# A change to a kernel

A Trainium2 kernel in raw Bass. Each change is traced through the code before it is run; then its result is given, and at the end why.

## The inputs

From the reference program:

~~~python
kernel_name = 'mk_seq_preln_d1_jaxref_r8_71c02e'
~~~

The reference program's inputs, by name, type and shape:

~~~text
L0_attn_x: float32 [2, 1024, 256]
L0_attn_q_kernel: float32 [256, 256]
L0_attn_k_kernel: float32 [256, 64]
L0_attn_v_kernel: float32 [256, 64]
L0_attn_out_kernel: float32 [256, 256]
L0_ffn_gate_w: float32 [60, 256]
L0_ffn_shared_gate_w: float32 [1, 256]
L0_ffn_w13: float32 [60, 352, 256]
L0_ffn_w2: float32 [60, 256, 176]
L0_ffn_se_gate_up_w: float32 [1408, 256]
L0_ffn_se_down_w: float32 [256, 704]
~~~

## The kernel

This version passes the check below. Parts that the changes do not touch are left out, as marked.

~~~python
import concourse.bass as bass
from concourse import mybir
from contextlib import ExitStack
def attention_moe_block(nc, x_in, wq_in, wk_in, wv_in, wo_in, gate_in, w13_in, w2_in,
                        sup_in, sdown_in, cos_in, sin_in, out):
    fp32 = mybir.dt.float32
    f32r = mybir.dt.float32r
    i32 = mybir.dt.int32
    u32 = mybir.dt.uint32
    ALU = mybir.AluOpType
    ACT = mybir.ActivationFunctionType
    X_AXIS = mybir.AxisListType.X
    P = 128
    TOK, C = x_in.shape
    KC = C // P
    NB = 2
    T = TOK // NB
    NT = TOK // P
    TB = T // P
    HD = 16
    NKV = wk_in.shape[1] // HD
    NH = wq_in.shape[1] // HD
    G = NH // NKV
    QC = 512
    NQC = T // QC
    TQ = QC // P
    KVC = NKV * HD
    QK = C + KVC
    NPAIR = NH // 2
    SLOTS = 4
    E = gate_in.shape[1] - 1
    TOPK = 4
    F2 = w13_in.shape[2] // KC
    F = F2 // 2
    FH = F // 2
    W13 = KC * F2
    WE = W13 + 2 * C
    BLK = P // 2
    NTILE = ((TOK * TOPK + (BLK - 1) * (E - 1)) // BLK + 1 + 1) // 2
    RING = 8
    RELAY = 2
    ROW = C + 1 + 2 * TOPK
    R_ID, R_W, R_E = C, C + 1, C + 1 + TOPK
    NACC = 3
    NXS = 12
    AHEAD = 3
    FS = sup_in.shape[1] // 2
    NFS = (FS + P - 1) // P
    HALVES = 2 * NKV * (T // P)
    STEPS = HALVES // 2
    NSB, NPB, LAG = 3, 6, 2
    def dram(name, shape, dt):
        return nc.dram_tensor(name, shape, dt, kind="Internal").ap()
    sorted_rows = dram("sorted_rows", (NTILE * P, ROW), fp32)
    acc = [dram(f"token_sum{a}", (TOK + P, C), fp32) for a in range(NACC)]
    x_tiles = x_in.rearrange("(t p) c -> p t c", p=P)
    out_tiles = out.rearrange("(t p) c -> p t c", p=P)
    ctx = ExitStack()
    with ctx:
        def keep(name, shape, dt=fp32):
            return ctx.enter_context(nc.sbuf_tensor(name, shape, dt))
        def sem(name):
            return ctx.enter_context(nc.semaphore(name))
        def sb(scope, name, shape, dt=fp32):
            return scope.enter_context(nc.sbuf_tensor(name, shape, dt))
        def ps(scope, name, cols):
            return scope.enter_context(nc.psum_tensor(name, [P, cols], fp32))
        xres = keep("xres", [P, NT, C])
        ident = keep("ident", [P, P])
        tri = keep("tri", [P, P], f32r)
        ones = keep("ones", [P, P], f32r)
        iota_e = keep("iota_e", [P, E])
        eps = keep("eps", [P, 2])
        init_row = keep("init_row", [P, ROW])
        token_id = keep("token_id", [P, NT], i32)
        iota_i = keep("iota_i", [P, E], i32)
        gw = keep("gw", [P, KC, E + 1])
        macc = keep("macc", [P, 2, E], f32r)
        lg = keep("lg", [P, NT, E + 1])
# ... lines 80 to 145 left out
        eid_b = sb(sm, "eid_b", [P, 2, P])
        expert_of = sb(sm, "expert_of", [P, NTILE])
        expert_i = sb(sm, "expert_i", [1, 2, NTILE], i32)
        slot_f = sb(sm, "slot_f", [P, NT, TOPK])
        slot = sb(sm, "slot", [P, NT * TOPK], i32)
# ... lines 151 to 169 left out
        sm7.close()
        fin = sb(sm6, "fin", [P, NACC, 2, TQ, C])
        rest = sb(sm6, "rest", [P, 4 * 2 * WE - NACC * 2 * TQ * C])
        xs = sb(sm6, "xs", [P, NXS, ROW])
        second_id = sb(sm6, "second_id", [BLK, NXS, 2])
        xsT = sb(sm6, "xsT", [P, 2, C])
        hg = sb(sm6, "hg", [P, 2, F])
        hh = sb(sm6, "hh", [P, 2, F])
        hT = sb(sm6, "hT", [FH, 2, 2 * P])
# ... lines 179 to 201 left out
        p_xs = [ps(sp6, f"p_xs{i}", 512) for i in range(2)]
        p_gu = [ps(sp6, f"p_gu{i}", 512) for i in range(2)]
        p_hT = [ps(sp6, f"p_hT{i}", 512) for i in range(2)]
        p_y = [ps(sp6, f"p_y{i}", 512) for i in range(2)]
# ... lines 206 to 251 left out
        mask_summed = sem("mask_summed")
        rank_ready = sem("rank_ready")
        xt2_ready = sem("xt2_ready")
        rows_copied = sem("rows_copied")
        x2T_copied = sem("x2T_copied")
        count_step = sem("count_step")
        totals_in_psum = sem("totals_in_psum")
        exp_in = sem("exp_in")
        exp_out = sem("exp_out")
        eid_ready = sem("eid_ready")
        eid_in_psum = sem("eid_in_psum")
        tables_ready = sem("tables_ready")
        base_ready = sem("base_ready")
        slot_sum = sem("slot_sum")
        slots_ready = sem("slots_ready")
        scattered = sem("scattered")
        sgu_in_psum = sem("sgu_in_psum")
        sup_high = sem("sup_high")
        sup_split = sem("sup_split")
        sdown_high = sem("sdown_high")
        sdown_split = sem("sdown_split")
        x2_high = sem("x2_high")
        x2_split = sem("x2_split")
        ssilu_ready = sem("ssilu_ready")
        h_high = sem("h_high")
        h_split = sem("h_split")
        sh_ready = sem("sh_ready")
        sdown_in_psum = sem("sdown_in_psum")
        shared_added = sem("shared_added")
        weights_slot = [sem(f"weights_slot{s}") for s in range(RING)]
        weights_arrived = sem("weights_arrived")
        w13_placed = sem("w13_placed")
        w2_placed = sem("w2_placed")
        xs_loaded = [sem(f"xs_loaded{s}") for s in range(4)]
        xsT_in_psum = sem("xsT_in_psum")
        xsT_ready = sem("xsT_ready")
        gu_in_psum = sem("gu_in_psum")
        silu_ready = sem("silu_ready")
        h_ready = sem("h_ready")
        hT_in_psum = sem("hT_in_psum")
        hT_ready = sem("hT_ready")
        tiles_done = sem("tiles_done")
        cw_ready = sem("cw_ready")
        y_ready = sem("y_ready")
        y_added = [sem(f"y_added{a}") for a in range(NACC)]
        acc_loaded = [sem(f"acc_loaded{c}") for c in range(NT // TQ)]
        acc_summed = sem("acc_summed")
        out_ready = sem("out_ready")
        out_stored = sem("out_stored")
        ROUNDS = NQC * NKV
        USTEPS = NQC * STEPS
        chain = [("encT", 0), ("encT", 1), ("proj", 0), ("proj", 1), ("x2T", 0), ("x2T", 1), ("route", 0), ("rank", 0)]
        behind = [0, 1, 2, 3, 10, 11, 15, 19]
        jobs = {u: [] for u in range(USTEPS + LAG + 2)}
        for r in range(ROUNDS):
            jobs[(r + 1) * TB + LAG].append(("turn", r, 0))
        for (kind, h), n in zip(chain, behind):
            jobs[NKV * TB + LAG + 2 + n].append((kind, 0, h))
        last_jobs = [(kind, 1, h) for kind, h in chain]
        NJOB = sum(map(len, jobs.values())) + len(last_jobs)
        jobs_before_last = NJOB - len(last_jobs)
        def bank_of(job):
            return p_o if job >= jobs_before_last and (job - jobs_before_last) % 2 else bench
        def two(ap):
            return ap[:, :, :].rearrange("p k (two f) -> p k two f", two=2)
        def block_cols(f):
            return slice(f * P, min(FS, (f + 1) * P))
        FS_LAST = FS - (NFS - 1) * P
        ENGINES = 4
        def stage_end(eng, n):
            eng.drain().then_inc(stage_done, 1)
            wait_apart(eng, stage_done, n * ENGINES)
        def wait_apart(eng, semaphore, count):
            if not isinstance(count, int):
                count = eng.to_reg(count)
                eng.wait_ge(consts_ready, 1)
            eng.wait_ge(semaphore, count)
        def adds_before(g, d, h):
            return g * (2 * NXS // NACC) + (2 * d + h) // NACC
        block = ctx.enter_context(nc.Block())
        @block.sync
        def _(sp):
# ... lines 334 to 342 left out
            sp.wait_ge(init_ready, 1)
            sp.dma_start(sorted_rows.rearrange("(t p) c -> p t c", p=P),
                         init_row[:, :].unsqueeze(1).to_broadcast([P, NTILE, ROW])).then_inc(sorted_init, 16)
            for a in range(NACC):
                sp.dma_start(acc[a].rearrange("(t p) c -> p t c", p=P),
                             init_row[:, 0:C].unsqueeze(1).to_broadcast([P, TOK // P + 1, C])).then_inc(sorted_init, 16)
            def load_expert(e, s):
                sp.dma_start(ring[:, s * WE:s * WE + W13],
                             w13_in[bass.ds(e, 1), :, :].rearrange("a p n -> p (a n)")).then_inc(weights_slot[s], 16)
                sp.dma_start(ring[0:FH, s * WE + W13:(s + 1) * WE],
                             w2_in[bass.ds(e, 1), :, :].rearrange("a p n -> p (a n)")).then_inc(weights_slot[s], 16)
            def relay(e, s):
                sp.wait_ge(weights_slot[s], (e // RING + 1) * 32 if isinstance(e, int) else (e // RING + 1) * 32)
                sp.sem_inc(weights_arrived, 1)
            sp.wait_ge(stage_done, 2 * NB * ENGINES)
            both = "(k p) (two f) -> p k two f"
            to, frm = sup[:, :, :].rearrange("p k (two f) -> p k two f", two=2), sup_in.rearrange(both, p=P, two=2)
            for cols, loaded in ((slice(0, 2 * P), sup_first_loaded), (slice(2 * P, FS), sup_loaded)):
                for k in range(KC):
                    sp.dma_start(to[:, k, :, cols], frm[:, k, :, cols]).then_inc(loaded, 16)
            last = FS - (NFS - 1) * P
            sp.dma_start(sdown[:, 0:NFS - 1, :],
# ... lines 365 to 371 left out
            def refill(e, s):
                free_at = sp.value_load(cnt_i[0:1, 3, bass.ds(e - RING, 1)], min_val=1, max_val=NTILE + 1)
                sp.wait_ge(tiles_done, free_at)
                load_expert(e, s)
                r = e - RELAY
                sp.wait_ge(weights_slot[(s - RELAY) % RING], ((r - (s - RELAY) % RING) // RING + 1) * 32
                           if isinstance(e, int) else rounds(r, (s - RELAY) % RING))
                sp.sem_inc(weights_arrived, 1)
            NR = (E - RING) // RING
            with sp.Fori(0, NR, 1) as j:
                for s in range(RING):
                    def rounds(r, slot_, j=j, s=s):
                        return (j + (2 if s >= RELAY else 1)) * 32
                    refill(j * RING + RING + s, s)
            for e in range(RING * (NR + 1), E):
                refill(e, e % RING)
            for e in range(E - RELAY, E):
                relay(e, e % RING)
            for a in range(NACC):
                sp.wait_ge(y_added[a], 16 * ((2 * NTILE - a + NACC - 1) // NACC))
            for c in range(NT // TQ):
                if c >= 2:
                    sp.wait_ge(acc_summed, (c - 1) * (NACC - 1))
                for a in range(NACC):
                    sp.dma_start(fin[:, a, c % 2, :, :],
                                 acc[a][c * QC:(c + 1) * QC, :].rearrange("(t p) c -> p t c", p=P))\
# ... lines 398 to 406 left out
        def _(pool):
# ... lines 408 to 436 left out
            with pool.Fori(0, NB, 1) as b:
# ... lines 438 to 450 left out
                for qc in range(NQC):
                    tile = b * TB + qc * TQ
                    wait_apart(pool, xn2_ready, tile + TQ)
                    nc.gpsimd.tensor_copy(rows[:, bass.ds(tile, TQ), 0:C], xn2[:, :, :]).then_inc(rows_copied, 1)
                    wait_apart(pool, xt2_ready, 2 * (2 * b + qc) + 2)
                    nc.gpsimd.tensor_copy(x2T[:, :, bass.ds(tile * P, QC)].rearrange("p k (q t) -> p q k t", t=P),
                                          xt2[:, :, :].rearrange("p h (q k t) -> p (h q) k t", q=2, k=KC))\
                        .then_inc(x2T_copied, 1)
                stage_end(pool, b * 2 + 2)
            pool.wait_ge(sorted_init, 16 * (1 + NACC))
            for t in range(NT):
                if t % TQ == 0:
                    pool.wait_ge(slots_ready, t // TQ + 1)
                for k in range(TOPK):
                    pool.indirect_dma_start(
                        sorted_rows, bass.IndirectOffsetOnAxis(ap=slot[:, t * TOPK + k:t * TOPK + k + 1], axis=0),
                        rows[:, t, :], None).then_inc(scattered, 16)
            stage_end(pool, 2 * NB + 1)
            def add_tile(g, d, reuse):
                i = g * NXS + d
                wait_apart(pool, y_ready, i + 1)
                for h in range(2):
                    ids = xs[0:BLK, d % NXS, R_ID:R_ID + 1] if h == 0 else second_id[:, d % NXS, 0:1]
                    a = (2 * d + h) % NACC
                    if reuse or 2 * d + h >= NACC:
                        wait_apart(pool, y_added[a], adds_before(g, d, h) * 16)
                    pool.indirect_dma_start(
                        acc[a], bass.IndirectOffsetOnAxis(ap=ids.bitcast(i32), axis=0),
                        ys[h * BLK:(h + 1) * BLK, d % NXS, :], None, compute_op=ALU.add).then_inc(y_added[a], 16)
            NG = NTILE // NXS
            for i in range(NXS):
                add_tile(0, i, False)
            with pool.Fori(1, NG, 1) as g:
                for d in range(NXS):
                    add_tile(g, d, True)
            for i in range(NG * NXS, NTILE):
                add_tile(i // NXS, i % NXS, True)
        @block.scalar
        def _(act):
            def copy(o, i_, **kw):
                return nc.scalar.activation(o, i_, ACT.Copy, **kw)
            def project_out(b, i):
                act.wait_ge(qkv_in_psum, b * TB + i + 1)
                pq = p_qkv[i % 2]
                nc.scalar.activation(sq_junk[:, 0:C], pq[:, 0:C], ACT.Square, scale=float(C) ** -0.5,
                                     accum_out=msq[:, i, 0:1]).then_inc(squares, 1)
                nc.scalar.activation(sq_junk[:, C:QK], pq[:, C:QK], ACT.Square, scale=float(KVC) ** -0.5,
                                     accum_out=msq[:, i, 1:2]).then_inc(squares, 1)
                copy(vext[:, i, :, 0:HD], pq[:, QK:QK + KVC].rearrange("p (h d) -> p h d", d=HD))
                copy(raw[:, i, :], pq[:, 0:QK]).then_inc(raw_ready, 1)
                act.wait_ge(squares, 2 * (b * TB + i) + 2)
# ... lines 502 to 504 left out
            with act.Fori(0, NB, 1) as b:
# ... lines 506 to 514 left out
                for i in range(TB):
                    for part in range(3):
# ... lines 517 to 519 left out
                        if part < 2:
                            last = copy(qst[:, 4 * part:4 * part + 4, cols], pst)
                        else:
                            copy(kst[0:64, 0, :, cols], pst[0:64])
                            last = copy(kst[64:128, 1, :, cols], pst[64:128])
# ... lines 525 to 533 left out
            def x2_high_part(c):
                if not isinstance(c, int) or c > 0:
                    act.wait_ge(sgu_in_psum, c * NFS)
                copy(x2h[:, :, :], x2T[:, :, bass.ds(c * QC, QC)]).then_inc(x2_high, 1)
            def shared_silu(c, f):
                n = c * NFS + f + 1
                pf = min(P, FS - f * P)
                act.wait_ge(sgu_in_psum, n)
                if f >= 2:
                    act.wait_ge(sh_ready, n - 2)
                nc.scalar.activation(sg[0:pf, f % 2, :], p_g[f % 2][0:pf, :], ACT.Silu).then_inc(ssilu_ready, 1)
            def h_high_part(c, f):
                pf = min(P, FS - f * P)
                act.wait_ge(sh_ready, c * NFS + f + 1)
                if isinstance(c, int) and c == f == 0:
                    act.wait_ge(sup_split, NFS)
                    act.wait_ge(sdown_split, 1)
                if f == 0 and (not isinstance(c, int) or c > 0):
                    act.wait_ge(sdown_in_psum, c * TQ)
                copy(shT_h[0:pf, f, :], sh[0:pf, f % 3, :]).then_inc(h_high, 1)
            def shared_chunk(c, last_one):
                for f in range(NFS):
                    shared_silu(c, f)
                    if f >= 1:
                        h_high_part(c, f - 1)
                h_high_part(c, NFS - 1)
                if not last_one:
                    x2_high_part(c + 1)
            act.wait_ge(exp_in, 1)
            nc.scalar.activation(ex[:, :, :], ex[:, :, :], ACT.Exp)
            nc.scalar.activation(top4[:, :, :], top4[:, :, :], ACT.Exp).then_inc(exp_out, 1)
            x2_high_part(0)
            act.wait_ge(sup_first_loaded, 16 * KC)
            for f in range(NFS):
                if f == 2:
                    act.wait_ge(sup_loaded, 16 * KC)
                blk = block_cols(f)
                copy(two(sup_h)[:, :, :, blk], two(sup)[:, :, :, blk]).then_inc(sup_high, 1)
            act.wait_ge(sdown_loaded, 32)
            copy(sdown_h[:, 0:NFS - 1, :], sdown[:, 0:NFS - 1, :])
            copy(sdown_h[0:FS_LAST, NFS - 1, :], sdown[0:FS_LAST, NFS - 1, :]).then_inc(sdown_high, 1)
            shared_chunk(0, False)
            with act.Fori(1, NT // TQ - 1, 1) as c:
                shared_chunk(c, False)
            shared_chunk(NT // TQ - 1, True)
            stage_end(act, 2 * NB + 1)
            def load_tile(i, d):
                act.dma_start(xs[:, d % NXS, :], sorted_rows[bass.ds(i * P, P), :]).then_inc(xs_loaded[d % 4], 16)
                act.dma_start(second_id[:, d % NXS, :],
                              sorted_rows[bass.ds(i * P + BLK, BLK), R_ID:R_ID + 2]).then_inc(xs_loaded[d % 4], 16)
            def tile(g, d, ahead, reuse_xs, first, place=True):
                i = g * NXS + d
                if place:
                    coming = experts(i + 1)
                act.wait_ge(gu_in_psum, i + 1)
                if reuse_xs:
                    for h in range(2):
                        back = d + AHEAD - NXS
                        act.wait_ge(y_added[(2 * back + h) % NACC], (adds_before(g, back, h) + 1) * 16)
                if ahead:
                    load_tile(i + AHEAD, (d + AHEAD) % NXS)
                if not first:
                    act.wait_ge(h_ready, i - 1)
                nc.scalar.activation(hg[:, d % 2, :], p_gu[d % 2][:, 0:F], ACT.Silu).then_inc(silu_ready, 1)
                if not (first and d == 0):
                    turn(i - 1, d - 1, first)
                if not first:
                    weigh(i - 2, d - 2)
                if place:
                    place_down(d + 1, *coming)
            def experts(i):
                e = [act.value_load(expert_i[0:1, h, bass.ds(i, 1)], min_val=0, max_val=E - 1) for h in range(2)]
                return act.snap(e[1] + 1), [act.snap((e_ % RING) * WE + W13) for e_ in e]
            def place_down(d, arrived, at):
                wait_apart(act, weights_arrived, arrived)
                for h in range(2):
                    last = copy(placed[0:FH, d % 4, h, W13:], ring[0:FH, bass.ds(at[h], 2 * C)])
                last.then_inc(w2_placed, 1)
            def turn(i, d, first):
                act.wait_ge(hT_in_psum, i + 1)
                if not first:
                    act.wait_ge(tiles_done, i - 1)
                copy(hT[:, d % 2, :], p_hT[d % 2][0:FH, 0:2 * P]).then_inc(hT_ready, 1)
            def weigh(i, d, reuse=True):
                act.wait_ge(tiles_done, i + 1)
                act.wait_ge(cw_ready, i + 1)
                copy(ys[:, d % NXS, :], p_y[d % 2][:, 0:C], scale=cw[:, d % NXS:d % NXS + 1]).then_inc(y_ready, 1)
            act.wait_ge(scattered, 16 * NT * TOPK)
            for i in range(AHEAD):
                load_tile(i, i)
            place_down(0, *experts(0))
            for i in range(NXS):
                tile(0, i, True, i + AHEAD >= NXS, i < 2)
            NG = NTILE // NXS
            with act.Fori(1, NG - 1, 1) as g:
                for d in range(NXS):
                    tile(g, d, True, True, False)
            for i in range((NG - 1) * NXS, NTILE):
                tile(i // NXS, i % NXS, i + AHEAD < NTILE, True, False, i + 1 < NTILE)
            turn(NTILE - 1, (NTILE - 1) % NXS, False)
            weigh(NTILE - 2, (NTILE - 2) % NXS)
            weigh(NTILE - 1, (NTILE - 1) % NXS)
        @block.vector
        def _(dve):
            v = nc.vector
            dve.wait_ge(consts_ready, 1)
            dve.wait_ge(x_loaded, 32)
            dve.wait_ge(small_loaded, 16 * 7)
            def rsqrt(value, y, t, eps_, step):
                step(v.tensor_scalar(value, value, eps_, None, ALU.add))
                step(v.tensor_single_scalar(y.bitcast(i32), value.bitcast(i32), 1, ALU.logical_shift_right))
                step(v.tensor_scalar(y.bitcast(i32), y.bitcast(i32), -1.0, float(0x5f3759df), ALU.mult, ALU.add))
                for _ in range(3):
                    step(v.tensor_tensor(t, y, y, ALU.mult))
                    step(v.scalar_tensor_tensor(out=t, in0=t, scalar=-0.5, in1=value, op0=ALU.mult, op1=ALU.mult))
                    step(v.scalar_tensor_tensor(out=y, in0=t, scalar=1.5, in1=y, op0=ALU.add, op1=ALU.mult))
            dve.wait_ge(wo_high, 1)
            v.tensor_tensor(wo_l[:, :, :], wo[:, :, :], wo_h[:, :, :].bitcast(fp32), ALU.subtract).then_inc(wo_split, 1)
            dve.wait_ge(wo_split, 1)
            RSQRT_STEPS = 12 + 1
            with dve.Fori(0, NB, 1) as b:
                done = [0]
                def step(ins):
                    done[0] += 1
                    ins.then_inc(newton_step, 1)
                    dve.wait_ge(newton_step, b * (5 * RSQRT_STEPS) + done[0])
                for i in range(TB):
                    last = v.bn_stats(st[:, i, :], xres[:, bass.ds(b * TB + i, 1), :].rearrange("p a c -> p (a c)"))
                last.then_inc(stats1, 1)
                wait_apart(dve, stats1, 2 * b + 1)
                for i in range(TB):
                    last = v.bn_aggr(mv[:, i, :], st[:, i, :])
# ... lines 666 to 669 left out
                for i in range(TB):
                    v.tensor_scalar(xn[:, i, :], xres[:, bass.ds(b * TB + i, 1), :].rearrange("p a c -> p (a c)"),
                                    mv[:, i, 0:1], rstd[:, i:i + 1], ALU.subtract, ALU.mult).then_inc(xn_ready, 1)
                for i in range(TB):
# ... lines 674 to 683 left out
                        def parts(ap, lo=lo, hi=hi):
                            return ap[:, lo:hi].rearrange("p (h two e) -> p h two e", two=2, e=HD // 2)
# ... lines 686 to 713 left out
                def on_bench(kind, qc, h):
                    bank = bank_of(job[0])
                    job[0] += 1
                    n = b * NJOB + job[0]
                    if kind == "turn":
                        dve.wait_ge(probs_used, b * USTEPS + (qc + 1) * TB)
                        v.tensor_copy(enr[:, qc % 2, :], p_o[:, :]).then_inc(heads_copied, 1)
# ... lines 721 to 730 left out
                    chunk = 2 * b + qc
                    tile = chunk * TQ
                    four = bass.ds(tile, TQ)
                    if kind == "x2T" and h == 0:
                        wait_apart(dve, bench_read, n - 1)
                        for q in range(TQ):
                            last = v.bn_stats(st2[:, q, :], xres[:, bass.ds(tile + q, 1), :]
                                              .rearrange("p a c -> p (a c)"))
                        last.then_inc(stats2, 1)
# ... lines 740 to 748 left out
                        for q in range(TQ):
                            v.tensor_scalar(xn2[:, q, :], xres[:, bass.ds(tile + q, 1), :]
                                            .rearrange("p a c -> p (a c)"), mv2[:, q, 0:1],
                                            newton[:, TB + q:TB + q + 1], ALU.subtract, ALU.mult)\
# ... lines 753 to 814 left out
            def step(ins):
                steps[0] += 1
                ins.then_inc(count_step, 1)
                dve.wait_ge(count_step, steps[0])
            def softmax_in():
                v.tensor_copy(rows[:, :, R_E:R_E + TOPK], chosen[:, :, :])
                v.tensor_tensor(ex[:, :, 0:E], lg[:, :, 0:E], top[:, :, 0:1].to_broadcast([P, NT, E]), ALU.subtract)
                v.tensor_scalar(ex[:, :, E], lg[:, :, E], -1.0, None, ALU.mult)
                v.tensor_tensor(top4[:, :, :], top[:, :, :], top[:, :, 0:1].to_broadcast([P, NT, TOPK]),
                                ALU.subtract).then_inc(exp_in, 1)
            def count_tiles():
                dve.wait_ge(totals_in_psum, 1)
                step(v.tensor_scalar(cnt_i[:, 0, :], p_tot[:, 0:E], float(BLK - 1), None, ALU.add))
                step(v.tensor_single_scalar(cnt_i[:, 1, :], cnt_i[:, 0, :], BLK.bit_length() - 1,
                                            ALU.logical_shift_right))
                step(v.tensor_scalar(cnt[:, 0, :], cnt_i[:, 1, :], 1.0, None, ALU.max))
                step(v.memset(cnt[:, 1, :], 1.0))
                step(v.tensor_tensor_scan(cnt[:, 2, :], cnt[:, 1, :], cnt[:, 0, :], 0.0, ALU.mult, ALU.add))
                step(v.tensor_tensor(cnt[:, 3, :], cnt[:, 2, :], cnt[:, 0, :], ALU.subtract))
                step(v.tensor_scalar(cnt[:, 4, :], cnt[:, 3, :], float(BLK), None, ALU.mult))
            def tile_tables():
                step(v.tensor_scalar(cnt_i[:, 2, :], cnt[:, 2, :], 1.0, None, ALU.add))
                step(v.tensor_single_scalar(cnt_i[:, 3, :], cnt_i[:, 2, :], 1, ALU.logical_shift_right))
                step(v.tensor_scalar(block_no[:, 0:1], token_id[:, 0:1], 2.0, None, ALU.mult))
                step(v.tensor_scalar(block_no[:, 1:2], token_id[:, 0:1], 2.0, 1.0, ALU.mult, ALU.add))
                step(v.tensor_scalar(cnt[:, 5, :], cnt[:, 2, :], block_no[:, 0:1], None, ALU.is_le))
                step(v.tensor_scalar(cnt[:, 6, :], cnt[:, 2, :], block_no[:, 1:2], None, ALU.is_le))
                step(v.tensor_reduce(eid[:, 0:2], cnt[:, 5:7, :], X_AXIS, ALU.add))
                step(v.tensor_scalar(eid[:, 2:4], eid[:, 0:2], float(E - 1), None, ALU.min))
                v.tensor_copy(eid_b[:, :, :], eid[:, 2:4].unsqueeze(2).to_broadcast([P, 2, P]))\
                    .then_inc(eid_ready, 1)
            def softmax_out():
                dve.wait_ge(exp_out, 1)
                step(v.tensor_reduce(den[:, :, 0:1], ex[:, :, 0:E], X_AXIS, ALU.add))
                step(v.tensor_scalar(den[:, :, 1:2], ex[:, :, E:E + 1], 1.0, None, ALU.add))
                step(v.reciprocal(den[:, :, :], den[:, :, :]))
                v.tensor_copy(sgate[:, :], den[:, :, 1])
                v.tensor_tensor(rows[:, :, R_W:R_W + TOPK], top4[:, :, :],
                                den[:, :, 0:1].to_broadcast([P, NT, TOPK]), ALU.mult)
            def slots(group):
                for t in range(group * TQ, (group + 1) * TQ):
                    for k in range(TOPK):
# ... lines 857 to 862 left out
                four = slice(group * TQ, (group + 1) * TQ)
                dve.wait_ge(base_ready, (group + 1) * TQ)
                v.tensor_tensor(slot_f[:, four, :], slot_f[:, four, :], rank[:, four, :], ALU.add)\
                    .then_inc(slot_sum, 1)
                dve.wait_ge(slot_sum, group + 1)
                v.tensor_copy(slot[:, group * TQ * TOPK:(group + 1) * TQ * TOPK],
                              slot_f[:, four, :].rearrange("p t k -> p (t k)")).then_inc(slots_ready, 1)
            def x2_low_part(c):
                dve.wait_ge(x2_high, c + 1)
                part = x2T[:, :, bass.ds(c * QC, QC)]
                v.tensor_tensor(x2l[:, :, :], part, x2h[:, :, :].bitcast(fp32), ALU.subtract)\
                    .then_inc(x2_split, 1)
            def sup_low_part(f):
                blk = block_cols(f)
                dve.wait_ge(sup_high, f + 1)
                v.tensor_tensor(two(sup_l)[:, :, :, blk], two(sup)[:, :, :, blk],
                                two(sup_h)[:, :, :, blk].bitcast(fp32), ALU.subtract).then_inc(sup_split, 1)
            def sdown_low_part():
                dve.wait_ge(sdown_high, 1)
                for rows_, f in ((P, slice(0, NFS - 1)), (FS_LAST, slice(NFS - 1, NFS))):
                    last = v.tensor_tensor(sdown_l[0:rows_, f, :], sdown[0:rows_, f, :],
                                           sdown_h[0:rows_, f, :].bitcast(fp32), ALU.subtract)
                last.then_inc(sdown_split, 1)
            def shared_product(c, f):
                n = c * NFS + f + 1
                pf = min(P, FS - f * P)
                dve.wait_ge(ssilu_ready, n)
                if f >= 3:
                    dve.wait_ge(h_split, n - 3)
                v.tensor_tensor(sh[0:pf, f % 3, :], sg[0:pf, f % 2, :], p_u[f % 2][0:pf, :], ALU.mult)\
                    .then_inc(sh_ready, 1)
            def h_low_part(c, f):
                pf = min(P, FS - f * P)
                dve.wait_ge(h_high, c * NFS + f + 1)
                v.tensor_tensor(shT_l[0:pf, f, :], sh[0:pf, f % 3, :], shT_h[0:pf, f, :].bitcast(fp32),
                                ALU.subtract).then_inc(h_split, 1)
            def shared_sums(c):
                for q in range(TQ):
                    one = bass.ds(c * TQ + q, 1)
                    xt = xres[:, one, :].rearrange("p a c -> p (a c)")
                    dve.wait_ge(sdown_in_psum, c * TQ + q + 1)
                    v.scalar_tensor_tensor(out=xt, in0=p_d[q % 2][:, 0:C], scalar=sgate[:, one], in1=xt,
                                           op0=ALU.mult, op1=ALU.add).then_inc(shared_added, 1)
            def shared_chunk(c, last_one):
                for f in range(NFS):
                    shared_product(c, f)
                    if f >= 1:
                        h_low_part(c, f - 1)
                h_low_part(c, NFS - 1)
                if not last_one:
                    x2_low_part(c + 1)
                shared_sums(c)
# ... lines 915 to 941 left out
            stage_end(dve, 2 * NB + 1)
            def evacuate(i, d, first):
                dve.wait_ge(xsT_in_psum, i + 1)
                if not first:
                    dve.wait_ge(gu_in_psum, i - 1)
                v.tensor_copy(xsT[:, d % 2, :], p_xs[d % 2][:, 0:C]).then_inc(xsT_ready, 1)
            def experts(i):
                e = [dve.value_load(expert_i[0:1, h, bass.ds(i, 1)], min_val=0, max_val=E - 1) for h in range(2)]
                return dve.snap(e[1] + 1), [dve.snap((e_ % RING) * WE) for e_ in e]
            def place_gate_up(i, d, arrived, at):
                if not (isinstance(i, int) and i < 4):
                    wait_apart(dve, gu_in_psum, i - 3)
                wait_apart(dve, weights_arrived, arrived)
                for h in range(2):
                    last = v.tensor_copy(placed[:, d % 4, h, 0:W13], ring[:, bass.ds(at[h], W13)])
                last.then_inc(w13_placed, 1)
            def tile_h(i, d, first, last_one, early, place=True):
                if place:
                    coming = experts(i + 2)
                if not last_one:
                    evacuate(i + 1, d + 1, first)
                v.scalar_tensor_tensor(out=cw4[:, d % NXS, :], in0=xs[:, d % NXS, R_E:R_E + TOPK],
                                       scalar=expert_of[:, bass.ds(i, 1)], in1=xs[:, d % NXS, R_W:R_W + TOPK],
                                       op0=ALU.is_equal, op1=ALU.mult, accum_out=cw[:, d % NXS:d % NXS + 1])\
                    .then_inc(cw_ready, 1)
                dve.wait_ge(silu_ready, i + 1)
                if not early:
                    dve.wait_ge(hT_in_psum, i - 1)
                v.tensor_tensor(hh[:, d % 2, :], hg[:, d % 2, :], p_gu[d % 2][:, F:F2], ALU.mult)\
                    .then_inc(h_ready, 1)
                if place:
                    place_gate_up(i + 2, d + 2, *coming)
# ... lines 974 to 978 left out
            NG = NTILE // NXS
# ... lines 980 to 984 left out
            for c in range(NT // TQ):
                xr = xres[:, c * TQ:(c + 1) * TQ, :]
                dve.wait_ge(acc_loaded[c], 16 * NACC)
                for a in range(1, NACC):
                    v.tensor_tensor(fin[:, 0, c % 2, :, :], fin[:, 0, c % 2, :, :], fin[:, a, c % 2, :, :], ALU.add)\
                        .then_inc(acc_summed, 1)
                    dve.wait_ge(acc_summed, c * (NACC - 1) + a)
                v.tensor_tensor(xr, xr, fin[:, 0, c % 2, :, :], ALU.add).then_inc(out_ready, 1)
        @block.tensor
        def _(pe):
            mm = nc.tensor.matmul
            tr = nc.tensor.transpose
            def project(b, i):
                n = b * TB + i + 1
                pe.wait_ge(xT_ready, n)
                if i >= 2:
                    pe.wait_ge(raw_ready, n - 2)
                for k in range(KC):
                    last = mm(p_qkv[i % 2][:, 0:C + 2 * KVC], xnT[:, i % 2, k * P:(k + 1) * P], wqkv[:, k, :],
                              start=(k == 0), stop=(k == KC - 1))
                last.then_inc(qkv_in_psum, 1)
            pe.wait_ge(consts_ready, 1)
            pe.wait_ge(small_loaded, 16 * 7)
            with pe.Fori(0, NB, 1) as b:
# ... lines 1009 to 1036 left out
                def scores(j):
                    qc, r, kb, half = j // HALVES, j % HALVES // (2 * TB), j % (2 * TB) // 2, j % 2
                    if j >= NSB:
                        pe.wait_ge(probs_ready, b * 2 * USTEPS + j - NSB + 1)
                    for g in range(2):
                        last = mm(p_s[j % NSB][:, g * QC:(g + 1) * QC], kst[:, g, r, kb * P:(kb + 1) * P],
                                  qst[:, 2 * r + half, qc * QC:(qc + 1) * QC], start=True, stop=True)
                    last.then_inc(scores_ready, 1)
                def values(u):
                    r, kb = u // TB, u % TB
                    pe.wait_ge(probs_ready, b * 2 * USTEPS + 2 * u + 2)
                    if kb == 0 and r >= 1:
                        pe.wait_ge(heads_copied, b * ROUNDS + r)
                    for g in range(G):
                        last = mm(p_o[32 * g:32 * g + 32, :], vext[:, kb, r % NKV, :],
                                  probs[:, (2 * u + g // 2) % NPB, (g % 2) * QC:(g % 2 + 1) * QC],
                                  start=(kb == 0), stop=(kb == TB - 1))
                    last.then_inc(probs_used, 1)
                job = [0]
                def on_bench(kind, qc, h):
                    n = b * NJOB + job[0]
                    chunk = 2 * b + qc
                    bank = bank_of(job[0])
                    if kind == "turn":
                        pe.wait_ge(heads_copied, b * ROUNDS + qc + 1)
                    elif kind == "x2T":
                        pe.wait_ge(xn2_ready, chunk * TQ + 2 * h + 2)
                    elif kind == "rank":
                        pe.wait_ge(mask_ready, chunk + 1)
                        if qc:
                            pe.wait_ge(macc_ready, chunk)
                    if job[0] > jobs_before_last and kind != "route":
                        pe.wait_ge(bench_read, n - 1)
                    elif job[0]:
                        pe.wait_ge(bench_read, n)
                    job[0] += 1
                    if kind == "turn":
                        for q in range(TQ):
                            last = tr(bench[:, q * P:(q + 1) * P], enr[:, qc % 2, q * P:(q + 1) * P], ident[:, :])
                    elif kind in ("encT", "x2T"):
                        for q in range(2):
                            src = enc[:, qc, 2 * h + q, :] if kind == "encT" else xn2[:, 2 * h + q, :]
                            for k in range(KC):
                                last = tr(bank[:, q * C + k * P:q * C + (k + 1) * P], src[:, k * P:(k + 1) * P],
# ... lines 1081 to 1089 left out
                    elif kind == "route":
                        for t in range(TQ):
                            for k in range(KC):
                                at = t % 2 * C + k * P
                                last = mm(bank[:, t * (E + 1):(t + 1) * (E + 1)], xt2[:, t // 2, at:at + P],
                                          gw[:, k, :], start=(k == 0), stop=(k == KC - 1))
                    else:
                        for t in range(TQ):
                            at = t * E
                            mm(bank[:, at:at + E], ones[:, :], macc[:, qc, :], start=True, stop=False)
                            for t_before in range(t):
                                mm(bank[:, at:at + E], ones[:, :], mask[:, t_before, :], start=False, stop=False)
                            last = mm(bank[:, at:at + E], tri[:, :], mask[:, t, :], start=False, stop=True)
                    last.then_inc(bench_filled, 1)
                for u in range(USTEPS + LAG + 2):
# ... lines 1105 to 1114 left out
                stage_end(pe, b * 2 + 2)
            mm(p_tot[:, 0:E], ones[:, :], macc[:, 0, :], start=True, stop=True).then_inc(totals_in_psum, 1)
            def shared_gate_up(c, f):
                n = c * NFS + f + 1
                pf = min(P, FS - f * P)
                if f == 0:
                    wait_apart(pe, x2_split, c + 1)
                if f >= 2:
                    wait_apart(pe, sh_ready, n - 2)
                for o, dst in ((0, p_g), (FS, p_u)):
                    for k in range(KC):
                        blk = slice(o + f * P, o + f * P + pf)
                        x_high, x_low = x2h[:, k, :], x2l[:, k, :]
                        high, low = sup_h[:, k, blk], sup_l[:, k, blk]
                        mm(dst[f % 2][0:pf, :], high, x_high, start=(k == 0), stop=False)
                        mm(dst[f % 2][0:pf, :], high, x_low, start=False, stop=False)
                        last = mm(dst[f % 2][0:pf, :], low, x_high, start=False, stop=(k == KC - 1))
                last.then_inc(sgu_in_psum, 1)
            def shared_down(c):
                def part(q, f):
                    pf = min(P, FS - f * P)
                    h_high_, h_low_ = (t[0:pf, f, q * P:(q + 1) * P] for t in (shT_h, shT_l))
                    high, low = sdown_h[0:pf, f, :], sdown_l[0:pf, f, :]
                    mm(p_d[q % 2][:, 0:C], h_high_, high, start=(f == 0), stop=False)
                    mm(p_d[q % 2][:, 0:C], h_high_, low, start=False, stop=False)
                    return mm(p_d[q % 2][:, 0:C], h_low_, high, start=False, stop=(f == NFS - 1))
                pe.wait_ge(h_split, c * NFS + NFS - 1)
                for q in range(2):
                    for f in range(NFS - 1):
                        part(q, f)
                pe.wait_ge(h_split, c * NFS + NFS)
                for q in range(2):
                    part(q, NFS - 1).then_inc(sdown_in_psum, 1)
                for q in range(2, TQ):
                    pe.wait_ge(shared_added, c * TQ + q - 1)
                    for f in range(NFS):
                        last = part(q, f)
                    last.then_inc(sdown_in_psum, 1)
                pe.wait_ge(shared_added, c * TQ + TQ)
            for f in range(NFS):
                pe.wait_ge(sup_split, f + 1)
                shared_gate_up(0, f)
            pe.wait_ge(sdown_split, 1)
            pe.wait_ge(eid_ready, 1)
            for h in range(2):
                last = mm(p_eid[:, h * P:(h + 1) * P], eid_b[:, h, :], ident[:, :], start=True, stop=True)
            last.then_inc(eid_in_psum, 1)
            shared_down(0)
            with pe.Fori(1, NT // TQ, 1) as c:
                for f in range(NFS):
                    shared_gate_up(c, f)
                shared_down(c)
            stage_end(pe, 2 * NB + 1)
            def turn_rows(i, d, group, first):
                pe.wait_ge(xs_loaded[d % 4], group)
                if not first:
                    pe.wait_ge(xsT_ready, i - 1)
                for k in range(KC):
                    last = tr(p_xs[d % 2][:, k * P:(k + 1) * P], xs[:, d % NXS, k * P:(k + 1) * P], ident[:, :])
                last.then_inc(xsT_in_psum, 1)
            def gate_up(i, d, first):
                pe.wait_ge(w13_placed, i + 1)
                pe.wait_ge(xsT_ready, i + 1)
                if not first:
                    pe.wait_ge(h_ready, i - 1)
                for k in range(KC):
                    for h in range(2):
                        last = mm(p_gu[d % 2][h * BLK:(h + 1) * BLK, 0:F2],
                                  xsT[:, d % 2, k * P + h * BLK:k * P + (h + 1) * BLK],
                                  placed[:, d % 4, h, k * F2:(k + 1) * F2], start=(k == 0), stop=(k == KC - 1))
                last.then_inc(gu_in_psum, 1)
            def turn_h(i, d, first):
                pe.wait_ge(h_ready, i + 1)
                if not first:
                    pe.wait_ge(hT_ready, i - 1)
                for k in range(2):
                    last = tr(p_hT[d % 2][0:FH, k * P:(k + 1) * P], hh[:, d % 2, k * FH:(k + 1) * FH], ident[:, :])
                last.then_inc(hT_in_psum, 1)
            def down(i, d, first):
                pe.wait_ge(w2_placed, i + 1)
                pe.wait_ge(hT_ready, i + 1)
                if not first:
                    pe.wait_ge(y_ready, i - 1)
                for k in range(2):
                    for h in range(2):
                        last = mm(p_y[d % 2][h * BLK:(h + 1) * BLK, 0:C],
                                  hT[:, d % 2, k * P + h * BLK:k * P + (h + 1) * BLK],
                                  placed[0:FH, d % 4, h, W13 + k * C:W13 + (k + 1) * C], start=(k == 0), stop=(k == 1))
                last.then_inc(tiles_done, 1)
            turn_rows(0, 0, 32, True)
            def steady(i, d, group):
                turn_rows(i + 1, d + 1, group, False)
                gate_up(i, d, False)
                turn_h(i - 1, d - 1, False)
                down(i - 2, d - 2, False)
            for i in range(NXS):
                turn_rows(i + 1, i + 1, ((i + 1) // 4 + 1) * 32, i + 1 < 2)
                gate_up(i, i, i < 2)
                if i >= 1:
                    turn_h(i - 1, i - 1, i - 1 < 2)
                if i >= 2:
                    down(i - 2, i - 2, i - 2 < 2)
            NG = NTILE // NXS
            with pe.Fori(1, NG, 1) as g:
                for d in range(NXS):
                    steady(g * NXS + d, d, (g * (NXS // 4) + (d + 1) // 4 + 1) * 32)
            for i in range(NG * NXS, NTILE + 2):
                if i + 1 < NTILE:
                    turn_rows(i + 1, (i + 1) % NXS, ((i + 1) // 4 + 1) * 32, False)
                if i < NTILE:
                    gate_up(i, i % NXS, False)
                if i - 1 < NTILE:
                    turn_h(i - 1, (i - 1) % NXS, False)
                down(i - 2, (i - 2) % NXS, False)
def _layout(inputs):
    import numpy as np
    a = {k.replace("L0_", ""): np.asarray(v) for k, v in inputs.items()}
    C, P = 256, 128
    E, F2, _ = a["ffn_w13"].shape
    F = a["ffn_w2"].shape[2]
    x = a["attn_x"].reshape(-1, C)
    w13 = a["ffn_w13"].transpose(0, 2, 1).reshape(E, C // P, P, F2).transpose(0, 2, 1, 3).reshape(E, P, -1)
    w2 = a["ffn_w2"].transpose(0, 2, 1).reshape(E, 2, F // 2, C).transpose(0, 2, 1, 3).reshape(E, F // 2, -1)
    HD, T = 16, a["attn_x"].shape[1]
    fraction = np.arange(0, HD, 2, dtype=np.float32) / np.float32(HD)
    inv_freq = (np.float32(1.0) / np.power(np.float32(10000.0), fraction)).astype(np.float32)
    angle = np.arange(T, dtype=np.float32)[:, None] * inv_freq[None, :]
    cos, sin = np.cos(angle).astype(np.float32), np.sin(angle).astype(np.float32)
    cos = np.concatenate([cos, cos], 1).reshape(T // P, P, HD).transpose(1, 0, 2)
    sin = np.concatenate([-sin, sin], 1).reshape(T // P, P, HD).transpose(1, 0, 2)
    return [x, a["attn_q_kernel"], a["attn_k_kernel"], a["attn_v_kernel"], a["attn_out_kernel"],
            np.concatenate([a["ffn_gate_w"], a["ffn_shared_gate_w"]], 0).T, w13, w2, a["ffn_se_gate_up_w"].T, a["ffn_se_down_w"].T,
            cos, sin]
_NAMES = ["x", "wq", "wk", "wv", "wo", "gate", "w13", "w2", "sup", "sdown", "cos", "sin"]
def kernel(**inputs):
    import numpy as _np
    import concourse.bacc as _bacc
    from concourse import mybir as _mybir
    from concourse.bass_utils import run_bass_kernel_spmd as _run
    nc = _bacc.Bacc("TRN2", target_bir_lowering=False, num_devices=1)
    arrays, args = {}, []
    for name, a in zip(_NAMES, _layout(inputs)):
        a = _np.ascontiguousarray(a)
        arrays[f"in_{name}_dram"] = a
        args.append(nc.dram_tensor(f"in_{name}_dram", a.shape, _mybir.dt.from_np(a.dtype), kind="ExternalInput").ap())
    shape = inputs["L0_attn_x"].shape
    out = nc.dram_tensor("out_0_dram", (shape[0] * shape[1], shape[2]), _mybir.dt.from_np(_np.dtype("float32")),
# ... lines 1262 to 1266 left out
~~~

## The check

Each version is built for the chip and then run in the instruction-level simulator with its race detector on. The run must end, and the outputs must be finite and agree with the reference within bounds. A version can fail by a data race, a semaphore race, a deadlock, NaN or inf, wrong values, a read of memory that it has not written, or a refusal by the build. The simulator fills memory that was never written with NaN and refuses most reads of bytes that still belong to an earlier tile.

## Change 1, to the kernel above

~~~diff
--- before.py
+++ after.py
@@ -43,7 +43,7 @@
     R_ID, R_W, R_E = C, C + 1, C + 1 + TOPK
     NACC = 3
     NXS = 12
-    AHEAD = 3
+    LG = 4
     FS = sup_in.shape[1] // 2
     NFS = (FS + P - 1) // P
     HALVES = 2 * NKV * (T // P)
@@ -282,7 +282,7 @@
         weights_arrived = sem("weights_arrived")
         w13_placed = sem("w13_placed")
         w2_placed = sem("w2_placed")
-        xs_loaded = [sem(f"xs_loaded{s}") for s in range(4)]
+        xs_loaded = [sem(f"xs_loaded{s}") for s in range(NXS // LG)]
         xsT_in_psum = sem("xsT_in_psum")
         xsT_ready = sem("xsT_ready")
         gu_in_psum = sem("gu_in_psum")
@@ -577,30 +577,26 @@
                 shared_chunk(c, False)
             shared_chunk(NT // TQ - 1, True)
             stage_end(act, 2 * NB + 1)
-            def load_tile(i, d):
-                act.dma_start(xs[:, d % NXS, :], sorted_rows[bass.ds(i * P, P), :]).then_inc(xs_loaded[d % 4], 16)
-                act.dma_start(second_id[:, d % NXS, :],
-                              sorted_rows[bass.ds(i * P + BLK, BLK), R_ID:R_ID + 2]).then_inc(xs_loaded[d % 4], 16)
-            def tile(g, d, ahead, reuse_xs, first, place=True):
+            def load_group(g, k):
+                first_tile = g * NXS + k * LG
+                n = min(LG, NTILE - first_tile) if isinstance(g, int) else LG
+                if not isinstance(g, int) or g > 0:
+                    for a in range(NACC):
+                        blocks = 2 * LG * (k + 1) - 2 * NXS
+                        act.wait_ge(y_added[a], (g * (2 * NXS // NACC) + (blocks - a + NACC - 1) // NACC) * 16)
+                place, loaded = k % (NXS // LG), xs_loaded[k % (NXS // LG)]
+                from_rows = sorted_rows[bass.ds(first_tile * P, n * P), :].rearrange("(t p) c -> p t c", p=P)
+                act.dma_start(xs[:, place * LG:place * LG + n, :], from_rows).then_inc(loaded, 16)
+                act.dma_start(second_id[:, place * LG:place * LG + n, :], from_rows[BLK:P, :, R_ID:R_ID + 2])\
+                    .then_inc(loaded, 16)
+            def tile(g, d, first, ahead=True, place=True):
                 i = g * NXS + d
                 if place:
                     coming = experts(i + 1)
                 act.wait_ge(gu_in_psum, i + 1)
-                if reuse_xs:
-                    for h in range(2):
-                        back = d + AHEAD - NXS
-                        act.wait_ge(y_added[(2 * back + h) % NACC], (adds_before(g, back, h) + 1) * 16)
-                if ahead:
-                    load_tile(i + AHEAD, (d + AHEAD) % NXS)
-                if not first:
-                    act.wait_ge(h_ready, i - 1)
-                nc.scalar.activation(hg[:, d % 2, :], p_gu[d % 2][:, 0:F], ACT.Silu).then_inc(silu_ready, 1)
-                if not (first and d == 0):
-                    turn(i - 1, d - 1, first)
-                if not first:
-                    weigh(i - 2, d - 2)
-                if place:
-                    place_down(d + 1, *coming)
+                if ahead and d % LG == 0:
+                    k = d // LG + 1
+                    load_group(g + k // (NXS // LG), k % (NXS // LG))
             def experts(i):
                 e = [act.value_load(expert_i[0:1, h, bass.ds(i, 1)], min_val=0, max_val=E - 1) for h in range(2)]
                 return act.snap(e[1] + 1), [act.snap((e_ % RING) * WE + W13) for e_ in e]
@@ -619,17 +615,16 @@
                 act.wait_ge(cw_ready, i + 1)
                 copy(ys[:, d % NXS, :], p_y[d % 2][:, 0:C], scale=cw[:, d % NXS:d % NXS + 1]).then_inc(y_ready, 1)
             act.wait_ge(scattered, 16 * NT * TOPK)
-            for i in range(AHEAD):
-                load_tile(i, i)
+            load_group(0, 0)
             place_down(0, *experts(0))
             for i in range(NXS):
-                tile(0, i, True, i + AHEAD >= NXS, i < 2)
+                tile(0, i, i < 2)
             NG = NTILE // NXS
             with act.Fori(1, NG - 1, 1) as g:
                 for d in range(NXS):
-                    tile(g, d, True, True, False)
+                    tile(g, d, False)
             for i in range((NG - 1) * NXS, NTILE):
-                tile(i // NXS, i % NXS, i + AHEAD < NTILE, True, False, i + 1 < NTILE)
+                tile(i // NXS, i % NXS, False, i // LG + 1 < (NTILE + LG - 1) // LG, i + 1 < NTILE)
             turn(NTILE - 1, (NTILE - 1) % NXS, False)
             weigh(NTILE - 2, (NTILE - 2) % NXS)
             weigh(NTILE - 1, (NTILE - 1) % NXS)
@@ -1165,8 +1160,9 @@
                     shared_gate_up(c, f)
                 shared_down(c)
             stage_end(pe, 2 * NB + 1)
-            def turn_rows(i, d, group, first):
-                pe.wait_ge(xs_loaded[d % 4], group)
+            def turn_rows(i, d, round_, first):
+                if d % LG == 0:
+                    pe.wait_ge(xs_loaded[d % NXS // LG], (round_ + d // NXS + 1) * 32)
                 if not first:
                     pe.wait_ge(xsT_ready, i - 1)
                 for k in range(KC):
@@ -1201,14 +1197,15 @@
                                   hT[:, d % 2, k * P + h * BLK:k * P + (h + 1) * BLK],
                                   placed[0:FH, d % 4, h, W13 + k * C:W13 + (k + 1) * C], start=(k == 0), stop=(k == 1))
                 last.then_inc(tiles_done, 1)
-            turn_rows(0, 0, 32, True)
-            def steady(i, d, group):
-                turn_rows(i + 1, d + 1, group, False)
+            turn_rows(0, 0, 0, True)
+            def steady(g, d):
+                i = g * NXS + d
+                turn_rows(i + 1, d + 1, g, False)
                 gate_up(i, d, False)
                 turn_h(i - 1, d - 1, False)
                 down(i - 2, d - 2, False)
             for i in range(NXS):
-                turn_rows(i + 1, i + 1, ((i + 1) // 4 + 1) * 32, i + 1 < 2)
+                turn_rows(i + 1, i + 1, 0, i + 1 < 2)
                 gate_up(i, i, i < 2)
                 if i >= 1:
                     turn_h(i - 1, i - 1, i - 1 < 2)
@@ -1217,10 +1214,10 @@
             NG = NTILE // NXS
             with pe.Fori(1, NG, 1) as g:
                 for d in range(NXS):
-                    steady(g * NXS + d, d, (g * (NXS // 4) + (d + 1) // 4 + 1) * 32)
+                    steady(g, d)
             for i in range(NG * NXS, NTILE + 2):
                 if i + 1 < NTILE:
-                    turn_rows(i + 1, (i + 1) % NXS, ((i + 1) // 4 + 1) * 32, False)
+                    turn_rows(i + 1, (i + 1) % NXS, (i + 1) // NXS, False)
                 if i < NTILE:
                     gate_up(i, i % NXS, False)
                 if i - 1 < NTILE:
~~~

### Trace

1. The hunks in order:
   - Constants: `AHEAD = 3` becomes `LG = 4`.
   - Semaphores: `xs_loaded` shrinks from 4 to `NXS // LG` = 3.
   - Scalar, first hunk: `load_tile` becomes `load_group`, which writes `xs` and `second_id` four slots at a time, waits on `y_added` and increments `xs_loaded`. `tile` gets the signature `(g, d, first, ahead, place)` and a shorter body.
   - Scalar, second hunk: one `load_group(0, 0)` replaces three `load_tile` calls, and the `tile` calls take the new arguments.
   - Tensor, first hunk: `turn_rows` waits on `xs_loaded` only when `d % LG == 0`.
   - Tensor, second and third hunks: `steady(g, d)` and the callers of `turn_rows` pass a round number.

2. Constants. In the printed lines `AHEAD` was used only by the scalar queue's loading code, which is replaced. Lines 179 to 201 and others are left out, so a hidden use cannot be excluded, and none is assumed. `NXS // LG` is exactly 3, so three groups cover slots 0-3, 4-7 and 8-11 without overlap.

3. Shapes in `load_group(0, 0)`. `first_tile` = 0 and, for a full group, n = 4, so `from_rows` covers 512 rows of `sorted_rows` viewed as [128, 4, ROW]. The destination `xs[:, 0:4, :]` is [128, 4, ROW], with partitions in dim 0. `from_rows[BLK:P, :, R_ID:R_ID + 2]` is [64, 4, 2], matching `second_id[:, 0:4, :]`. The DRAM side may stride as it does here. All are fp32, so the scalar queue's DMA needs no cast; the Trainium skill ties casting to the gpsimd queue. These operands are legal.

4. Is the data there before the load? `act.wait_ge(scattered, 16 * NT * TOPK)` still precedes the first `load_group`, and it demands the full count of all scatters. `exp_out`, `stage_end` and the rest are untouched. This closes.

5. Can an intermediate `xs_loaded` count let PE through? Each group makes two DMAs of 16 on one semaphore, and `turn_rows(0, 0, 0, True)` waits for (0 + 0 + 1) * 32 = 32, the sum of both. The next use of that semaphore is the same group place a round later. `load_group(1, 0)` is issued at d = 8 of round 0, after `act.wait_ge(gu_in_psum, 9)`. That `gate_up` follows `turn_rows` of tile 0 on PE, so the first wait has already passed. In `steady` at d = 11, `turn_rows(.., 12, g)` gives index 12 % 12 // 4 = 0 and value (g + 1 + 1) * 32, the next round. This closes.

6. Are slots overwritten while still in use? For g = 1, k = 0, `blocks` = 8 - 24 = -16. For a = 0 the count is 8 + (-14 // 3) = 8 - 5 = 3, for a = 1 it is 8 + (-15 // 3) = 3, and for a = 2 it is 8 + (-16 // 3) = 8 - 6 = 2. The sum is 8 adds, exactly the two blocks of each of tiles 0-3, which are the last readers of their `xs` ids. For a middle g at k = 1, `blocks` = -8 and the counts are 8g - 2, 8g - 3 and 8g - 3; the sum 24g - 8 covers all blocks through tile 7 of the previous round. The reuse arithmetic closes.

7. Now the body of `tile`. After the diff it holds `i = g * NXS + d`, `coming = experts(i + 1)` when `place`, `act.wait_ge(gu_in_psum, i + 1)` and the conditional `load_group`. The next line is `def experts(i)`. The removed lines include not only the loading code but also these:
   - `act.wait_ge(h_ready, i - 1)`
   - the `ACT.Silu` activation with `.then_inc(silu_ready, 1)`
   - `turn(i - 1, d - 1, first)`
   - `weigh(i - 2, d - 2)`
   - `place_down(d + 1, *coming)`

   No plus line brings any of them back. Is one issued elsewhere? The scalar tail keeps `turn(NTILE - 1, ...)` and two `weigh` calls, and `place_down(0, ...)` stays before the loop. No printed scalar line increments `silu_ready` now, and the scalar block's left-out ranges lie well before this expert stage.

8. Who needs `silu_ready`? DVE's `tile_h` has `dve.wait_ge(silu_ready, i + 1)`, so tile 0 needs 1. The semaphore stays at its starting value. DVE therefore stops before `.then_inc(h_ready, 1)`, and `h_ready` stays 0. This wait in `tile_h` is printed.

9. PE by hand. `turn_rows(0)` passes. In trip i = 0, `turn_rows(1, 1, 0, True)` needs no group wait, and `gate_up(0)` needs `w13_placed` 1 and `xsT_ready` 1. DVE's startup calls are left out, so how far PE gets is not fully fixed. At the furthest, in trip i = 1, `turn_rows(2)` and `gate_up(1)` run and PE reaches `turn_h(0, 0, True)`, which waits for `h_ready` >= 1. That never comes. PE stops with `gu_in_psum` at most 2.

10. ACT by hand. `tile(0, 0)` waits for `gu_in_psum` 1, then issues `load_group(0, 1)` without a reuse wait because g is the integer 0. `tile(0, 1)` waits for 2. `tile(0, 2)` waits for 3, which PE would produce only after `turn_h(0)`. ACT stops there, and the tail `turn` and `weigh` calls are never reached. Had they been reached, `turn` waits on `hT_in_psum`, which also stays at 0.

11. Pool and SP. `add_tile(0, 0, False)` waits for `y_ready` 1, incremented only in `weigh`, so Pool stops. SP's `refill` waits on `tiles_done` of at least 1, which only `down` raises, and at the latest SP stops at `y_added`. Every queue ends in a wait.

12. Does another failure come first? Before the stall, `hg` is not read, because DVE waits on `silu_ready` first. `p_gu` is read by nobody and `ys` is not read. `xs` is read by DVE for tile 0 only after `evacuate(1)` waits for `xsT_in_psum` 2, which follows PE's wait for the whole group. No race, NaN or stale read is met on the way.

13. Even without the missing Silu, `w2_placed` would stay at 1, since `place_down` runs only once, and `down(1)` would wait for 2. The omission blocks on several semaphores at once. Forecast: the grouped loads are sound, but the chain Silu to `silu_ready` to `h_ready` to `turn_h` is broken on every schedule, so the kernel hangs at the first expert tile. The shape of the edit suggests a lost tail of a function, not a deliberate stub.

Verdict before the run: it deadlocks (chance of passing: 2 in 100).

### Result

The version deadlocked.

~~~text
DeadlockException: Deadlock detected!
simulate(): machine quiescent with 14 timeline(s) still parked — deadlock:
  The program has branches, so an instruction said to be still to come may never run.
  Core 0: DVE is stuck at I-4881 (TensorTensor, kernel.py:965): silu_ready (Sem191) is 0 and must be >= 1. Nothing found on this core adds to it.
  Core 0: SP is stuck at I-9261 (FusedRegOps, just before kernel.py:350): tiles_done (Sem195) is 0 and must be >= 2. PE I-8522 (Matmult, kernel.py:1196) would add 1, but comes 15 instructions after I-8502, where PE is stuck; 33 more instructions would add to it.
  Core 0: PL is stuck at I-818 (RegisterMove, just before kernel.py:477): y_ready (Sem197) is 0 and must be >= 1. ACT I-3544 (Activation, kernel.py:491) would add 1, but comes 330 instructions after I-2485, where ACT is stuck; 1 more instruction would add to it.
  Core 0: PE is stuck at I-8502 (Matmult, kernel.py:1187): h_ready (Sem192) is 0 and must be >= 1. DVE I-4881 (TensorTensor, kernel.py:965) would add 1, but DVE is st
~~~

## Trying a fix

Steps 7 to 9 found this: the scalar `tile` lost its tail. DVE is stuck with `silu_ready` 0 against 1, PE with `h_ready` 0 against 1, PL with `y_ready` 0 against 1. The repair is to restore `Silu`, its `h_ready` wait, `turn`, `weigh` and `place_down`.

~~~diff
--- before.py
+++ after.py
@@ -598,4 +598,13 @@
                     k = d // LG + 1
                     load_group(g + k // (NXS // LG), k % (NXS // LG))
+                if not first:
+                    act.wait_ge(h_ready, i - 1)
+                nc.scalar.activation(hg[:, d % 2, :], p_gu[d % 2][:, 0:F], ACT.Silu).then_inc(silu_ready, 1)
+                if not (first and d == 0):
+                    turn(i - 1, d - 1, first)
+                if not first:
+                    weigh(i - 2, d - 2)
+                if place:
+                    place_down(d + 1, *coming)
             def experts(i):
                 e = [act.value_load(expert_i[0:1, h, bass.ds(i, 1)], min_val=0, max_val=E - 1) for h in range(2)]
~~~

Every expert tile again gets its Silu, transpose copy, weighting and down weights, so the semaphore chain closes. The new risk is the grouped loading, now run in full. At d = 8 `load_group` waits for the adds of tiles 0 to 3 of that round, while `weigh` has already issued tile 5, so it should not block. The partial last group and the register-held row slice remain smaller risks. Chance of passing: 88 in 100.

The patched version passed the check.

The pass confirms that the restored tail ends the deadlock and that the grouped loads hold in simulation; the patched version was not run on a chip. The patch cures the fault and keeps the whole change. The `y_ready` wait belongs to step 11, not to steps 7 to 9.

## Why change 1 failed

A wait whose increment no queue can reach never ends; the rule comes from the code and the message. Before the change, each call of `tile` issued the Silu with its increment and then the calls that feed the other queues. A chip would likely hang too (not run), since the Trainium skill's page on debugging hangs names unsatisfiable semaphore waits as a cause.

The trace in hindsight. The forecast of a deadlock was right. Steps 7 and 8 decided it and hold: the removed lines were listed, and `silu_ready` was matched to its waiter in `tile_h`.

Step 9 left PE's stopping point partly open because DVE's startup calls are left out; the message settles it at the wait on `h_ready`. Step 11's "at least 1" for SP is a lower bound, and the run shows 2. Step 10's stop of ACT at `gu_in_psum` 3 is not confirmed in print, since the message breaks off before an entry for ACT. Step 13's further block on `w2_placed` is gone from the patched version, which restores `place_down(d + 1, *coming)`. The pass also agrees with steps 5 and 6 on the grouped loads in the simulator.

To carry over. When a rewrite replaces the body of a function, list every deleted compute call, wait and semaphore increment, and match each to a surviving one or show that nothing needs it any more.
